# A change to a kernel

A Trainium2 kernel in raw Bass. Each change is traced through the code before it is run; then its result is given, and at the end why.

## The inputs

The reference program's inputs, by name, type and shape:

~~~text
x: float32 [16, 256, 128]
ctx_1024: float32 [16, 64, 128]
mask_BxS2_bf1: bool [16, 64]
L0_xattn_Wq: float32 [1024, 128]
L0_xattn_Wkv: float32 [2048, 128]
L0_xattn_Wout: float32 [128, 1024]
L0_xattn_b_out: float32 [128]
L0_ffn_Wqkv: float32 [6, 128, 3072]
L0_ffn_q_scale: float32 [6, 64]
L0_ffn_k_scale: float32 [6, 64]
L0_ffn_Wo: float32 [6, 1024, 128]
L0_ffn_ln_g: float32 [6, 128]
L0_ffn_ln_b: float32 [6, 128]
L0_ffn_W1: float32 [6, 128, 682]
L0_ffn_b1: float32 [6, 682]
L0_ffn_W2: float32 [6, 341, 128]
L0_ffn_b2: float32 [6, 128]
L1_xattn_projection: float32 [32, 128]
L1_ffn_clip_x: float32 [1]
L1_ffn_clip_down: float32 [1]
L1_ffn_w_gate: float32 [352, 128]
L1_ffn_w_up: float32 [352, 128]
L1_ffn_w_down: float32 [128, 352]
L2_xattn_Wk1: float32 [128, 128]
L2_xattn_Wq1: float32 [128, 128]
L2_xattn_Wv1: float32 [128, 128]
L2_xattn_Wk2: float32 [128, 128]
L2_xattn_Wq2: float32 [128, 128]
L2_xattn_Wv2: float32 [128, 128]
L2_xattn_W1: float32 [128, 128]
L2_xattn_b1: float32 [128]
L2_xattn_W2: float32 [128, 128]
L2_xattn_b2: float32 [128]
L2_xattn_gamma: float32 [128]
L2_xattn_beta: float32 [128]
L2_ffn_W_fc: float32 [512, 128]
L2_ffn_ln_w: float32 [512]
L2_ffn_ln_b: float32 [512]
L2_ffn_W_proj: float32 [128, 512]
L3_xattn_W: float32 [128, 128]
L3_xattn_b: float32 [128]
L3_ffn_Ws: float32 [128, 8]
L3_ffn_bs: float32 [8]
L3_ffn_W1: float32 [8, 128, 512]
L3_ffn_b1: float32 [8, 512]
L3_ffn_W2: float32 [8, 512, 128]
L3_ffn_b2: float32 [8, 128]
~~~

## The kernel

This version passes the check below. Parts that the changes do not touch are left out, as marked.

~~~python
from contextlib import ExitStack
import numpy as np
import concourse.bass as bass
from concourse import mybir
F32 = mybir.dt.float32
BF16 = mybir.dt.bfloat16
I32 = mybir.dt.int32
U8 = mybir.dt.uint8
ALU = mybir.AluOpType
ACT = mybir.ActivationFunctionType
AX_X = mybir.AxisListType.X
BATCH, SEQ, DIM = 16, 256, 128
DEPTH, WINDOW, HALF = 6, 32, 341
CTX = 64
TILES = BATCH * SEQ // 128
PASS_TOK = 512
PASS_TILES = PASS_TOK // 128
PASSES = BATCH * SEQ // PASS_TOK
HEADS, HEAD_DIM = 16, 64
INNER = HEADS * HEAD_DIM
GROUP = 8
# ... lines 22 to 26 left out
        self.engine, self.semaphore, self.count = engine, semaphore, 0
# ... lines 28 to 51 left out
        last = vector.scalar_tensor_tensor(out, work, 1.5, out, ALU.add, ALU.mult)
# ... lines 53 to 56 left out
    engine.nop(nofuse=True)
def over(ap, shape):
    return ap.unsqueeze(len(ap.shape)).broadcast_to(shape)
# ... lines 60 to 63 left out
    chain.wait()
    for t in range(PASS_TILES):
        chain.mark(nc.vector.bn_aggr(mv[:, t, :], stats[:, t, :]))
    chain.wait()
    chain.link(nc.vector.tensor_scalar(var[:, 0, :], mv[:, :, 1], eps, None, ALU.add))
    chain.link(rsqrt(nc.vector, chain, var[:, 1, :], var[:, 0, :], var[:, 2, :]))
    for t in range(PASS_TILES):
        last = nc.vector.tensor_scalar(out(t), source(t), mv[:, t, 0:1], var[:, 1, t:t + 1], ALU.subtract, ALU.mult)
        if t < PASS_TILES - 1:
            chain.mark(last)
    return last
def cross_attention(nc, x_all, ident, dram, s_all, kept):
    w_vo_next, rot_dram = kept["w_vo"], kept["rot_dram"]
    SCALE = HEAD_DIM ** -0.5
    MASKED = 3e38
    N = 2 * TILES
    PASS_CHUNKS = 2 * PASS_TILES
    with ExitStack() as ctx:
        def sb(name, shape, dt=F32):
            return ctx.enter_context(nc.sbuf_tensor("x_" + name, shape, dt))
        used = []
        def sem(name):
            used.append(ctx.enter_context(nc.semaphore("x_" + name)))
            return used[-1]
        bank = [ctx.enter_context(nc.psum_tensor(f"x_bank{i}", [128, 512], F32)) for i in range(8)]
        score_bank, unit_bank, mix_bank, prob_bank, x_bank = bank[0:2], bank[2:4], bank[4:6], bank[6], bank[7]
        fold_bank = (bank[4], bank[5], bank[0], bank[1], bank[4], bank[5], bank[6], bank[7])
# ... lines 91 to 97 stand in the diff
        rot_const = w_k_flat[:, 0:512].rearrange("p (a n d) -> p a n d", a=2, n=4)
        head_scale = w_q_flat[:, 0:DEPTH * 256].rearrange("p (l n d) -> p l n d", l=DEPTH, n=4)
# ... lines 100 to 108 stand in the diff
        g = sb("g", [128, 2, 2, HEADS, CTX])
        vo = sb("vo", [128, 2, 2, PAIRS, DIM])
        score = sb("score", [128, 2, GROUP, CTX])
        stat = sb("stat", [128, 2, 3, GROUP])
        prob = sb("prob", [128, 2, GROUP, CTX])
        prob_t = sb("prob_t", [128, 2, 4, 128])
        s_stats, s_mv, s_var = sb("s_stats", [128, TILES, 6]), sb("s_mv", [128, TILES, 2]), sb("s_var", [128, 3, TILES])
# ... lines 116 to 122 stand in the diff
        prob_made, prob_turned, prob_t_made = sem("prob_made"), sem("prob_turned"), sem("prob_t_made")
        mixed, added = sem("mixed"), sem("added")
        const_in, rot_made, kept_in = sem("const_in"), sem("rot_made"), sem("kept_in")
        rot_out = [sem(f"rot_out{b}") for b in range(2)]
        next_in, next_folded, next_made, band_made = sem("next_in"), sem("next_folded"), sem("next_made"), sem("band_made")
        ctx.callback(clear, nc, used)
        block = ctx.enter_context(nc.Block())
        def x_tile(t):
            return x_all[:, DIM * t:DIM * t + DIM]
        @block.sync
        def _(sp):
            def load_x(p):
                at = slice(PASS_TOK * p, PASS_TOK * p + PASS_TOK)
                sp.dma_start(x_all[:, at], dram["x"][:, at]).then_inc(x_in[p], 16)
            sp.dma_start(w_k[:, :, :], dram["x_Wk"]).then_inc(w_k_in, 16)
            for n in range(2):
                half = slice(64 * n, 64 * n + 64)
                sp.dma_start(w_q[half, :, n, :], dram["x_Wq"][half, :, :]).then_inc(w_q_in, 16)
            load_x(0)
            sp.dma_start(ctx_t[:, :], dram["ctx_t"]).then_inc(ctx_in, 16)
            sp.dma_start(mask_in[:, :], dram["mask"]).then_inc(mask_arrived, 16)
            sp.dma_start(w_v[:, :, :], dram["x_Wv"]).then_inc(w_v_in, 16)
# ... lines 145 to 151 stand in the diff
            sp.dma_start(rot_const, dram["rot"]).then_inc(const_in, 16)
            sp.dma_start(head_scale, dram["qk_scale"]).then_inc(const_in, 16)
            sp.dma_start(band_in[:, :, :], dram["band"]).then_inc(const_in, 16)
            sp.wait_ge(fold_made, 8)
            sp.dma_start(w_v[:, :, :], dram["Wv_t"][0:PAIRS].rearrange("b p n -> p b n")).then_inc(next_in, 16)
            for n in range(2):
                half = slice(64 * n, 64 * n + 64)
                sp.dma_start(w_out[half, :, n, :], dram["Wo"][0:PAIRS].rearrange("b p n -> p b n")[half]).then_inc(next_in, 16)
            def first_of(name):
                return dram[name][0:1]
            sp.dma_start(kept["ctx_1"][:, :, 0:DIM], dram["ctx_rows"]).then_inc(kept_in, 16)
            sp.dma_start(kept["w_qk"][:, :, :], first_of("Wqk").rearrange("a p n d -> (a p) n d")).then_inc(kept_in, 16)
            sp.dma_start(kept["ln_cols"][:, :], first_of("cols").rearrange("a p n -> (a p) n")[:, 0:2]).then_inc(kept_in, 16)
            sp.dma_start(kept["w_1"][:, :], first_of("W1").rearrange("a p n -> (a p) n")).then_inc(kept_in, 16)
            sp.dma_start(kept["cols"][:, :], first_of("cols").rearrange("a p n -> (a p) n")[:, 2:8]).then_inc(kept_in, 16)
            sp.dma_start(kept["w_2"][:, :, :], first_of("W2").rearrange("a p n d -> (a p) n d")).then_inc(kept_in, 16)
            for layer in range(DEPTH):
                sp.wait_ge(rot_made, layer + 1)
                sp.dma_start(rot_dram[layer], rot_part[layer % 2]).then_inc(rot_out[layer % 2], 16)
            sp.wait_ge(rot_out[0], 16 * (DEPTH // 2))
            sp.wait_ge(rot_out[1], 16 * (DEPTH // 2))
            sp.dma_start(kept["rot"][:, :, :, :].rearrange("p a n d -> p (a n d)"), rot_dram[0]).then_inc(kept_in, 16)
            sp.wait_ge(kept_in, 112)
        @block.gpsimd
# ... lines 176 to 184 stand in the diff
            pool.wait_ge(band_made, 1)
            for layer in range(DEPTH):
                if layer > 0:
                    pool.wait_ge(rot_made, layer)
                if layer >= 2:
                    pool.wait_ge(rot_out[layer % 2], 16 * (layer // 2))
                nc.gpsimd.tensor_tensor(rot_part[layer % 2].rearrange("p (a n d) -> p a n d", a=2, n=4), rot_const,
                                        head_scale[:, layer].unsqueeze(1).broadcast_to([128, 2, 4, 64]), ALU.mult).then_inc(rot_made, 1)
        @block.tensor
        def _(pe):
            def turn_x(p):
                pe.wait_ge(normed, p + 1)
                if p == 1:
                    pe.wait_ge(fold_made, 8)
                for t in range(PASS_TILES):
                    last = nc.tensor.transpose(x_bank[:, 128 * t:128 * t + 128], xn[:, p % 2, 128 * t:128 * t + 128], ident[:, :])
                last.then_inc(x_turned, 1)
            def fold(n):
                if n == 0:
                    pe.wait_ge(w_k_in, 16)
                    pe.wait_ge(w_q_in, 32)
                    pe.wait_ge(zeroed, 2)
                if n == 4:
                    pe.wait_ge(w_v_in, 16)
                    pe.wait_ge(w_out_in, 32)
                    pe.wait_ge(zeroed, 4)
# ... lines 211 to 219 left out
            def unit(p, u):
                n = 8 * p + u
                if n >= 2:
                    pe.wait_ge(unit_made, n - 1)
                to = unit_bank[n % 2]
                if u < 4:
                    if p == 0:
                        pe.wait_ge(ctx_in, 16)
                        pe.wait_ge(fold_made, u + 1)
                    for h in range(4):
                        last = nc.tensor.matmul(to[:, 128 * h:128 * h + 128], fold_q[:, 2 * u + h // 2, h % 2, :], ctx_t[:, 2 * CTX * p:2 * CTX * p + 2 * CTX], start=True, stop=True)
                else:
                    b, q = (u - 4) // 2, u % 2
                    if p == 0:
                        pe.wait_ge(fold_made, 6 + 2 * q)
                    at = CTX * (2 * p + b)
                    for n in range(2):
                        last = nc.tensor.matmul(to[64 * n:64 * n + 64, :], ctx_t[:, at:at + CTX], fold_v[:, n, 4 * q:4 * q + 4, :], start=True, stop=True)
                last.then_inc(unit_done, 1)
            def scores(j):
                t, half = j // 2, j % 2
                p, b = t // PASS_TILES, (t % PASS_TILES) // 2
                if t % PASS_TILES == 0 and half == 0:
                    pe.wait_ge(xn_t_made, p + 1)
                if t % PASS_TILES == 0:
                    pe.wait_ge(unit_made, 8 * p + 2 * half + 2)
                if j < 2:
                    pe.wait_ge(fold_made, 3 + j)
# ... lines 248 to 254 stand in the diff
            def turn_prob(j):
                pe.wait_ge(prob_made, j + 1)
                if j >= 1:
                    pe.wait_ge(prob_t_made, j)
                else:
                    pe.wait_ge(fold_made, 7)
                for b in range(4):
                    last = nc.tensor.transpose(prob_bank[:, 128 * b:128 * b + 128], prob[:, j % 2, 2 * b:2 * b + 2, :].rearrange("p a c -> p (a c)"), ident[:, :])
                last.then_inc(prob_turned, 1)
            def mix(j):
                t, half = j // 2, j % 2
                p, batch = t // PASS_TILES, (t % PASS_TILES) // 2
                pe.wait_ge(prob_t_made, j + 1)
                pe.wait_ge(unit_made, 8 * p + 8)
                if half == 0 and t >= 2:
                    pe.wait_ge(added, t - 1)
                to = mix_bank[t % 2][:, 0:DIM]
                if half == 0:
                    nc.tensor.matmul(to, ones[:, :], b_out[:, :], start=True, stop=False)
                for b in range(4):
                    last = nc.tensor.matmul(to, prob_t[:, j % 2, b, :], vo[:, p % 2, batch, 4 * half + b, :], start=False, stop=(half == 1 and b == 3))
                last.then_inc(mixed, 1)
            def fold_next(b):
                if b == 0:
                    pe.wait_ge(next_in, 48)
                if b < 2:
# ... lines 281 to 283 left out
                to = (unit_bank + score_bank)[b]
                for k in range(2):
                    last = nc.tensor.matmul(to[:, 256 * k:256 * k + 256], w_v[:, 2 * b + k, :], w_out[:, 2 * b + k, :, :], start=True, stop=True)
                last.then_inc(next_folded, 1)
            pe.wait_ge(consts, 2)
# ... lines 289 to 293 left out
            pe.wait_ge(mask_made, 3)
            for i in range(N + 3):
# ... lines 296 to 298 left out
                if i == 0:
# ... lines 300 to 303 left out
                    pe.wait_ge(b_in, 16)
# ... lines 305 to 315 left out
        def _(dve):
            chain = Chain(dve, own_v)
# ... lines 318 to 335 left out
            def soften(j):
                dve.wait_ge(scores_done, j + 1)
                if j >= 2:
                    dve.wait_ge(prob_made, j - 1)
                source = score_bank[j % 2][:, :].rearrange("p (h c) -> p h c", c=CTX)
                chain.link(nc.vector.tensor_reduce(stat[:, j % 2, 0, :], source, AX_X, ALU.max))
                nc.vector.tensor_tensor(score[:, j % 2, :, :], source, over(stat[:, j % 2, 0, :], [128, GROUP, CTX]), ALU.subtract).then_inc(lowered, 1)
            def weigh(j):
                dve.wait_ge(exped, j + 1)
                chain.link(nc.vector.tensor_reduce(stat[:, j % 2, 1, :], score[:, j % 2, :, :], AX_X, ALU.add))
                chain.link(nc.vector.reciprocal(stat[:, j % 2, 2, :], stat[:, j % 2, 1, :]))
                if j >= 2:
                    dve.wait_ge(prob_turned, j - 1)
                nc.vector.tensor_tensor(prob[:, j % 2, :, :], score[:, j % 2, :, :], over(stat[:, j % 2, 2, :], [128, GROUP, CTX]), ALU.mult).then_inc(prob_made, 1)
            def add(t):
                dve.wait_ge(mixed, 2 * t + 2)
                nc.vector.tensor_tensor(x_tile(t), x_tile(t), mix_bank[t % 2][:, 0:DIM], ALU.add).then_inc(added, 1)
            def stats_of_sum(t):
                dve.wait_ge(added, t + 1)
                chain.link(nc.vector.bn_stats(s_stats[:, t, :], x_tile(t)))
                chain.mark(nc.vector.bn_aggr(s_mv[:, t, :], s_stats[:, t, :]))
            def normalise_sum(t):
                nc.vector.tensor_scalar(s_all[:, DIM * t:DIM * t + DIM], x_tile(t), s_mv[:, t, 0:1], s_var[:, 1, t:t + 1], ALU.subtract, ALU.mult)
            take_stats(0)
            deviations(slice(0, PASS_TILES), mv, var)
            normalise_x(0)
            dve.wait_ge(mask_arrived, 16)
            nc.vector.tensor_copy(mask_f[:, :], mask_in[:, :]).then_inc(mask_made, 1)
# ... lines 364 to 370 stand in the diff
                if 1 <= i <= N:
                    weigh(i - 1)
                if i < N:
                    soften(i)
                if i < PASSES - 2:
                    take_stats(i + 2)
                if i == PASSES - 2:
                    deviations(slice(PASS_TILES, TILES), mv, var)
                if p + 1 < PASSES and slot == (6 if p == 0 else 4):
                    normalise_x(p + 1)
                if i >= 5 and i % 2 and i <= N + 3:
                    t = (i - 5) // 2
                    add(t)
                    stats_of_sum(t)
                    if t % PASS_TILES == PASS_TILES - 1:
                        deviations(slice(t - PASS_TILES + 1, t + 1), s_mv, s_var)
                if i >= 12 and slot >= 4:
                    normalise_sum(PASS_TILES * ((i - 12) // PASS_CHUNKS) + slot - 4)
        @block.scalar
        def _(act):
            def fold_copy(n):
                act.wait_ge(folded, n + 1)
                source = fold_bank[n][:, :]
                if n < 4:
                    at, source = fold_q[:, 2 * n:2 * n + 2, :, :], source.rearrange("p (b n d) -> p b n d", b=2, n=2)
                else:
                    at, source = fold_v[:, :, 2 * (n - 4):2 * (n - 4) + 2, :], source.rearrange("p (b n d) -> p n b d", b=2, n=2)
# ... lines 398 to 453 left out
def shifted_layers(nc, x_all, ident, ident_bf, dram, kept, following):
# ... lines 455 to 461 left out
    with ExitStack() as ctx:
        def sb(name, shape, dt=F32):
            return ctx.enter_context(nc.sbuf_tensor("f_" + name, shape, dt))
        used = []
        def sem(name):
            used.append(ctx.enter_context(nc.semaphore("f_" + name)))
            return used[-1]
        bank = [ctx.enter_context(nc.psum_tensor(f"f_bank{i}", [128, 512], F32)) for i in range(8)]
        Q, K, V, T, S, P, Y, F = range(8)
# ... lines 471 to 486 left out
        score = sb("score", [128, 2, GROUP, 64])
        prob = sb("prob", [128, 2, GROUP, 64])
        stat = sb("stat", [128, 2, 3, GROUP])
# ... lines 490 to 500 left out
        zeroed, off_zeroed, k_t_cleared, following_in = sem("zeroed"), sem("off_zeroed"), sem("k_t_cleared"), sem("following_in")
# ... lines 502 to 505 left out
        own_v = sem("own_vector")
# ... lines 507 to 543 left out
        def _(sp):
            def rows(name, layer):
                return dram[name][bass.ds(layer, 1)].rearrange("a p n -> (a p) n")
            def load_qk(g, layer):
                source = dram["Wqk"][bass.ds(layer, 1)].rearrange("a p n d -> (a p) n d")
# ... lines 549 to 562 left out
            def load_w_2(layer):
                sp.dma_start(w_2[:, :, :], dram["W2"][bass.ds(layer, 1)].rearrange("a p n d -> (a p) n d")).then_inc(w_2_in, 16)
# ... lines 565 to 573 left out
            sp.wait_ge(zeroed, 2)
# ... lines 575 to 671 left out
            for name, to in following["loads"]:
                sp.dma_start(to, dram[name]).then_inc(following_in, 16)
# ... lines 674 to 965 left out
        def _(dve):
            chain = Chain(dve, own_v)
            nc.vector.memset(xs_t[:, :, :], 0.0).then_inc(zeroed, 1)
            nc.vector.memset(wo_pair[:, :, :], 0.0).then_inc(zeroed, 1)
# ... lines 970 to 977 left out
            def rotate(p, t, g, n, part):
                i = 2 * t + g
                slot, half = 2 * (t % 2) + g, t % 2
                c_tab = rot[:, half, 2 * n, :].unsqueeze(1).broadcast_to([128, GROUP, HEAD_DIM])
                s_tab = rot[:, half, 2 * n + 1, :].rearrange("p (s d) -> p s d", s=2).unsqueeze(1).broadcast_to([128, GROUP, 2, 32])
                if part == 0:
# ... lines 984 to 988 left out
                    source = flat((Q, K)[n]).rearrange("p (h d) -> p h d", h=GROUP)
                    nc.vector.tensor_tensor(rot_a[:, slot, n, :].rearrange("p (h d) -> p h d", h=GROUP), source, c_tab, ALU.mult)
                else:
                    swapped = flat((Q, K)[n]).rearrange("p (h s d) -> p h s d", h=GROUP, s=2)[:, :, ::-1, :]
                    nc.vector.tensor_tensor(rot_b[:, g, n, :].rearrange("p (h s d) -> p h s d", h=GROUP, s=2), swapped, s_tab, ALU.mult).then_inc((q_rotated, k_rotated)[n], 1)
            def length(p, t, g):
                dve.wait_ge(q_squared, count(p, 2 * t + g))
                nc.vector.tensor_reduce(sums[:, g, :], squares[:, g, :, :].rearrange("p n (h d) -> p (n h) d", h=GROUP), AX_X, ALU.add).then_inc(lengths, 1)
# ... lines 997 to 1018 left out
            def highest(p, t, g):
# ... lines 1020 to 1022 left out
                nc.vector.tensor_tensor(score[:, g, :, :], flat(S).rearrange("p (h c) -> p h c", c=64),
                                        over(stat[:, g, 0, :], [128, GROUP, 64]), ALU.subtract).then_inc(shifted, 1)
# ... lines 1025 to 1209 left out
        def _(pool):
# ... lines 1211 to 1231 left out
            def scale(p, t, g):
# ... lines 1233 to 1236 left out
                heads = rot_a[:, slot, :, :].rearrange("p n (h d) -> p (n h) d", h=GROUP)
                nc.gpsimd.tensor_tensor(heads, heads, over(norm[:, 16 * g:16 * g + 16], [128, 16, HEAD_DIM]), ALU.mult).then_inc(qk_normed, 1)
            def weigh(p, t, g):
# ... lines 1240 to 1242 left out
                nc.gpsimd.tensor_tensor(prob[:, g, :, :], score[:, g, :, :], over(stat[:, g, 2, :], [128, GROUP, 64]), ALU.mult).then_inc(prob_made, 1)
# ... lines 1244 to 1294 left out
        def _(act):
            act.wait_ge(zeroed, 2)
# ... lines 1297 to 1503 left out
def kernel_attention_and_ffn(nc, x_all, s_all, ident, dram, given):
# ... lines 1505 to 1511 left out
    KV_ROUNDS = -(-BATCH // KV_SLOTS)
    with ExitStack() as ctx:
        def sb(name, shape, dt=F32):
            return ctx.enter_context(nc.sbuf_tensor("k_" + name, shape, dt))
        used = []
        def sem(name):
            used.append(ctx.enter_context(nc.semaphore("k_" + name)))
            return used[-1]
# ... lines 1520 to 1522 left out
        phi_k = sb("phi_k", [CTX, BATCH, M])
        kvz = sb("kvz", [M, BATCH, DIM + 1])
# ... lines 1525 to 1533 left out
        diag, ones, out_scale = sb("diag", [128, 128]), sb("ones", [128, 128]), sb("out_scale", [128, 128])
# ... lines 1535 to 1541 left out
        consts, own_v = sem("consts"), sem("own_vector")
# ... lines 1543 to 1561 left out
        def _(pool):
            nc.gpsimd.memset(plus[:, :], ROUND).then_inc(consts, 1)
            nc.gpsimd.memset(minus[:, :], -ROUND).then_inc(consts, 1)
            for p in range(Q, PASSES):
                nc.gpsimd.tensor_tensor(of_pass(x_all, p), of_pass(x_all, p), of_pass(s_all, p), ALU.add).then_inc(pool_added, 1)
            nc.gpsimd.memset(ctx_1[:, :, DIM:DIM + 1], 1.0).then_inc(consts, 1)
            nc.gpsimd.memset(ones[:, :], 1.0).then_inc(consts, 1)
# ... lines 1569 to 1573 left out
        def _(pe):
            def values(r):
# ... lines 1576 to 1578 left out
                for b in range(KV_SLOTS * r, min(BATCH, KV_SLOTS * r + KV_SLOTS)):
# ... lines 1580 to 1640 left out
            for b in range(BATCH):
                last = nc.tensor.matmul(bank[2][0:CTX, M * b:M * b + M], ctx_t[:, CTX * b:CTX * b + CTX], proj[:, :], start=True, stop=True)
            last.then_inc(k_done, 1)
            pe.wait_ge(consts, 4)
# ... lines 1645 to 1647 left out
            for k in range(2 * K):
                to = tile(bank[k // 4], k % 4)
                last = nc.tensor.transpose(to, w_gu[:, k, :], ident[:, :])
                if k % 4 == 3 or k == 2 * K - 1:
                    last.then_inc(w_turned, 1)
            for k in range(K):
                to = tile(bank[1], 2 + k) if k < 2 else tile(bank[3], 0)
                last = nc.tensor.transpose(to, w_d[:, 128 * k:128 * k + 128], ident[:, :])
                if k > 0:
                    last.then_inc(w_turned, 1)
            nc.tensor.matmul(tile(bank[3], 1), ones[:, :], diag[:, :], start=True, stop=True).then_inc(d_spread, 1)
# ... lines 1659 to 1673 left out
        def _(dve):
            chain = Chain(dve, own_v)
# ... lines 1676 to 1729 left out
            def add_out(p):
                dve.wait_ge(downed, p + 1)
                tiles = [128, PASS_TILES, 128]
                nc.vector.tensor_tensor(y[:, p % 2, :].rearrange("p (t n) -> p t n", n=128), bank[p % 2][:, :].rearrange("p (t n) -> p t n", n=128),
                                        out_scale[:, :].unsqueeze(1).broadcast_to(tiles), ALU.mult).then_inc(y_made, 1)
# ... lines 1735 to 1785 left out
        def _(act):
            def norm(k, p, source, to):
                act.wait_ge(rooted[k], p // Q + 1)
                for t in range(PASS_TILES):
                    at = PASS_TILES * p + t
                    last = nc.scalar.activation(tile(to, t), tile(source, t), ACT.Identity, bias=shift[:, k, at:at + 1], scale=var[:, k, 1, at:at + 1])
# ... lines 1792 to 1806 left out
            def copy_values(r):
                act.wait_ge(kv_done, r + 1)
                n = min(BATCH - KV_SLOTS * r, KV_SLOTS)
# ... lines 1810 to 1861 left out
            act.wait_ge(consts, 2)
# ... lines 1863 to 1888 left out
def two_attentions(nc, x_all, ident, ident_bf, dram, given, following):
# ... lines 1890 to 1898 left out
    with ExitStack() as ctx:
        def sb(name, shape, dt=F32):
            return ctx.enter_context(nc.sbuf_tensor("a_" + name, shape, dt))
        used = []
        def sem(name):
            used.append(ctx.enter_context(nc.semaphore("a_" + name)))
            return used[-1]
# ... lines 1906 to 1934 left out
        first_in, rest_in, causal_made, beta_made, own_v = sem("first_in"), sem("rest_in"), sem("causal_made"), sem("beta_made"), sem("own_vector")
# ... lines 1936 to 1954 left out
        def _(sp):
            for i, name in enumerate(W_NAMES):
                sp.dma_start(w[:, i, :], dram[name]).then_inc(first_in if i < 5 else rest_in, 16)
                if i == 2:
                    sp.dma_start(causal_in[:, :], dram["causal"]).then_inc(first_in, 16)
            sp.dma_start(rows[:, :, :], dram["a_rows"]).then_inc(rest_in, 16)
            sp.dma_start(cols[:, :], dram["a_cols"]).then_inc(rest_in, 16)
            sp.dma_start(next_w[:, 0, :], dram["g_fc"]).then_inc(next_in, 16)
            sp.dma_start(next_w[:, 1, :], dram["g_proj"]).then_inc(next_in, 16)
            sp.dma_start(following["affine"][:, :, :], dram["g_affine"]).then_inc(next_in, 16)
        @block.tensor
        def _(pe):
# ... lines 1967 to 1997 left out
            def scores(p):
# ... lines 1999 to 2004 left out
                for t in (1, 3, 0, 2):
                    size = 128 * (t % 2 + 1)
                    to = (bank[0] if t % 2 else bank[1])[:, size * (t // 2):size * (t // 2) + size]
                    at = SEQ * (t // 2)
                    nc.tensor.matmul(to, tile(q1[:, p % Q, :], t), k1[:, p % Q, at:at + size], start=True, stop=False, skip_group_check=True)
                    last = nc.tensor.matmul(to[:, size - 128:size], ident_bf[:, :], causal[:, :], start=False, stop=True, skip_group_check=True)
# ... lines 2011 to 2150 left out
        def _(pool):
            tiles = [128, PASS_TILES, 128]
            def row(i):
                return rows[:, i, :].unsqueeze(1).broadcast_to(tiles)
            def by_tile(ap):
                return ap.rearrange("p (t n) -> p t n", n=128)
            def scale_and_shift(norm, p, beta):
# ... lines 2158 to 2162 left out
                source, to = by_tile(hat[:, p % Q, :]), by_tile(n[:, p % Q, :])
                nc.gpsimd.tensor_tensor(to, source, row(GAMMA), ALU.mult).then_inc(n_scaled, 1)
                pool.wait_ge(n_scaled, 3 * Q * (p // Q) + Q * (norm - 1) + p % Q // (2 if norm == 3 and p >= Q else 1) + 1)
                nc.gpsimd.tensor_tensor(to, to, beta, ALU.add).then_inc(n_made, 1)
# ... lines 2167 to 2170 left out
            for g in range(GROUPS):
                for i in range(Q):
                    scale_and_shift(1, Q * g + i, row(BETA))
                for i in range(Q):
                    scale_and_shift(2, Q * g + i, beta_b2[:, :].unsqueeze(1).broadcast_to(tiles))
# ... lines 2176 to 2178 left out
        def _(dve):
            chain = Chain(dve, own_v)
# ... lines 2181 to 2268 left out
            def scale_and_shift(p):
                dve.wait_ge(hatted[3], p + 1)
                tiles = [128, PASS_TILES, 128]
                source, to = (ap.rearrange("p (t n) -> p t n", n=128) for ap in (hat[:, p % Q, :], n[:, p % Q, :]))
                chain.wait()
                dve.wait_ge(y3_made, p + 1)
                chain.link(nc.vector.tensor_tensor(to, source, rows[:, GAMMA, :].unsqueeze(1).broadcast_to(tiles), ALU.mult))
                chain.link(nc.vector.tensor_tensor(to, to, rows[:, BETA, :].unsqueeze(1).broadcast_to(tiles), ALU.add))
# ... lines 2277 to 2351 left out
        def _(act):
            def norm(k, p, source, to):
                act.wait_ge(rooted[k], p // Q + 1 + (1 if k == 0 and p > 0 else 0))
                for t in range(PASS_TILES):
                    at = PASS_TILES * (p % Q) + t
                    last = nc.scalar.activation(tile(to, t), tile(source, t), ACT.Identity, bias=shift[:, k, at:at + 1], scale=var[:, k, 1, at:at + 1])
# ... lines 2358 to 2501 left out
def ternary_ffn(nc, x_all, ident, dram, given, following):
# ... lines 2503 to 2506 left out
    with ExitStack() as ctx:
        def sb(name, shape, dt=F32):
            return ctx.enter_context(nc.sbuf_tensor("g_" + name, shape, dt))
        used = []
        def sem(name):
            used.append(ctx.enter_context(nc.semaphore("g_" + name)))
            return used[-1]
# ... lines 2514 to 2522 left out
        following_in, own_v = sem("following_in"), sem("own_vector")
# ... lines 2524 to 2534 left out
        def _(sp):
            for name, to in following["loads"]:
                sp.dma_start(to, dram[name]).then_inc(following_in, 16)
            sp.wait_ge(following_in, 16 * len(following["loads"]))
        @block.tensor
        def _(pe):
# ... lines 2541 to 2560 left out
            def turn_h(p):
                pe.wait_ge(normed_by_vector, p + 1)
                pe.wait_ge(normed_by_scalar, p + 1)
                for k in range(K):
                    if K * p + k >= 2:
                        pe.wait_ge(hn_t_made, K * p + k - 1)
                    to = bank[5 + k % 2]
                    for t in range(PASS_TILES):
                        last = nc.tensor.transpose(tile(to, t), h[:, p % 3, t, 128 * k:128 * k + 128], ident[:, :])
# ... lines 2570 to 2580 left out
        def _(dve):
            chain = Chain(dve, own_v)
# ... lines 2583 to 2590 left out
            def next_roots():
                chain.wait()
                at = slice(0, GROUP_TILES)
                to, spread, by = following["var"], following["mv"], following["shift"]
                chain.link(nc.vector.tensor_scalar(to[:, 0, :], spread[:, at, 1], 1e-5, None, ALU.add))
                chain.link(rsqrt(nc.vector, chain, to[:, 1, :], to[:, 0, :], to[:, 2, :]))
                chain.link(nc.vector.scalar_tensor_tensor(by[:, :], spread[:, at, 0], -1.0, to[:, 1, :], ALU.mult, ALU.mult))
# ... lines 2598 to 2680 left out
EXPERTS = 8
FF = 512
CHUNKS = FF // 128
CAPACITY = BATCH * SEQ // EXPERTS
TOP_BIT = 29
ROW = DIM + EXPERTS
def experts(nc, x_all, ident, dram, out, given):
    table = nc.dram_tensor("e_table", (TILES * 128, ROW), F32, kind="Internal").ap()
    chosen = nc.dram_tensor("e_chosen", (EXPERTS * CAPACITY,), I32, kind="Internal").ap()
    with ExitStack() as ctx:
# ... lines 2691 to 2693 left out
        b1 = ctx.enter_context(nc.sbuf_tensor("e_b1", [128, EXPERTS * CHUNKS], F32))
        b2 = ctx.enter_context(nc.sbuf_tensor("e_b2", [128, EXPERTS * DIM], F32))
        slots = ctx.enter_context(nc.sbuf_tensor("e_slots", [128, EXPERTS, CAPACITY // 128], I32))
        w_in = ctx.enter_context(nc.semaphore("e_w_in"))
        x_kept = ctx.enter_context(nc.semaphore("e_x_kept"))
        table_in = ctx.enter_context(nc.semaphore("e_table_in"))
        prob_in = ctx.enter_context(nc.semaphore("e_prob_in"))
        slots_in = ctx.enter_context(nc.semaphore("e_slots_in"))
        ctx.callback(clear, nc, [w_in, x_kept, table_in, prob_in, slots_in])
        attend_and_route(nc, x_all, ident, dram, out, prob, table, (w1, w2, b1, b2), w_in, x_kept, table_in, prob_in, given)
        choose(nc, dram, ident, prob, chosen, slots, slots_in)
        apply_experts(nc, ident, out, table, slots, (w1, w2, b1, b2), (w_in, x_kept, table_in, prob_in, slots_in))
def attend_and_route(nc, x_all, ident, dram, out, prob, table, weights, w_in, x_kept, table_in, prob_in, given):
    GROUPS = 2
    Q = PASSES // GROUPS
    GROUP_TILES = Q * PASS_TILES
    Y, R = 0, 1
    LAG = Q + 3
    with ExitStack() as ctx:
        def sb(name, shape, dt=F32):
            return ctx.enter_context(nc.sbuf_tensor("y_" + name, shape, dt))
        used = []
        def sem(name):
            used.append(ctx.enter_context(nc.semaphore("y_" + name)))
            return used[-1]
        x_bank, r_bank, proj_bank, s_bank, st_bank, o_bank_a, o_bank_b, route_bank = (
# ... lines 2720 to 2728 stand in the diff
        score_t = sb("score_t", [CTX, 2, PASS_TOK])
        stat = sb("stat", [128, 2, 3, PASS_TILES])
        rn, rn_t = sb("rn", [128, PASSES * PASS_TOK]), sb("rn_t", [128, 2, PASS_TOK])
        r_score = sb("r_score", [128, 2, PASS_TILES, EXPERTS])
        r_stat = sb("r_stat", [128, 2, 3, PASS_TILES])
        ones_set, own_v = sem("ones_set"), sem("own_vector")
        rooted = (sem("y_rooted"), sem("r_rooted"))
        tiles_normed = (sem("y_normed"), sem("r_normed"))
        x_turned, xn_t_made, proj_done, proj_made, s_done, s_lowered, s_exped, s_turned, s_t_made, o_done, x_added = (
            sem(i) for i in ("x_turned", "xn_t_made", "proj_done", "proj_made", "s_done", "s_lowered", "s_exped", "s_turned", "s_t_made", "o_done", "x_added"))
        r_turned, rn_t_made, r_done, r_lowered, r_exped, p_made = (
            sem(i) for i in ("r_turned", "rn_t_made", "r_done", "r_lowered", "r_exped", "p_made"))
        ctx.callback(clear, nc, used)
        block = ctx.enter_context(nc.Block())
        def of_pass(ap, p):
            return ap[:, PASS_TOK * p:PASS_TOK * p + PASS_TOK]
        def tile(ap, t):
            return ap[:, 128 * t:128 * t + 128]
        @block.sync
        def _(sp):
            for held, name in zip(weights, ("e_W1", "e_W2", "e_b1", "e_b2")):
                flat = held[:, :] if len(held.shape) == 2 else held[:, :, :] if len(held.shape) == 3 else held[:, :, :, :]
                sp.dma_start(flat, dram[name]).then_inc(w_in, 16)
            rows = table.rearrange("(p t) n -> p t n", t=TILES)
            for p in range(PASSES):
                sp.wait_ge(x_added, p + 1)
                sp.dma_start(of_pass(out, p), of_pass(x_all, p)).then_inc(x_kept, 16)
            for p in range(PASSES):
                sp.wait_ge(tiles_normed[R], p + 1)
                sp.dma_start(rows[:, PASS_TILES * p:PASS_TILES * (p + 1), 0:DIM], of_pass(rn, p).rearrange("p (t n) -> p t n", n=DIM)).then_inc(table_in, 16)
            sp.wait_ge(p_made, PASSES)
            sp.dma_start(rows[:, :, DIM:ROW], prob[:, :].rearrange("p (t n) -> p t n", n=EXPERTS)).then_inc(prob_in, 16)
            sp.wait_ge(table_in, 16 * PASSES)
# ... lines 2762 to 2767 stand in the diff
                pe.wait_ge(tiles_normed[Y], p + 1)
                pe.wait_ge(xn_t_made, p)
                for t in range(PASS_TILES):
                    last = nc.tensor.transpose(tile(x_bank, t), tile(xn[:, p % 2, :], t), ident[:, :])
                last.then_inc(x_turned, 1)
            def project(p):
                pe.wait_ge(xn_t_made, p + 1)
                pe.wait_ge(proj_made, p)
                nc.tensor.matmul(proj_bank[:, :], w[:, :], xn_t[:, p % 2, :], start=True, stop=True).then_inc(proj_done, 1)
            def scores(p):
                pe.wait_ge(proj_made, p + 1)
                pe.wait_ge(s_lowered, p)
                for t in range(PASS_TILES):
                    at = CTX * (2 * p + t // 2)
                    last = nc.tensor.matmul(s_bank[:, CTX * t:CTX * t + CTX], tile(proj_t[:, p % 2, :], t), ctx_t[:, at:at + CTX], start=True, stop=True)
                last.then_inc(s_done, 1)
            def turn_s(p):
                pe.wait_ge(s_exped, p + 1)
                pe.wait_ge(s_t_made, p)
                for t in range(PASS_TILES):
                    last = nc.tensor.transpose(st_bank[0:CTX, 128 * t:128 * t + 128], score[:, p % 2, t, :], ident[:, :])
                last.then_inc(s_turned, 1)
            def attend(p):
                pe.wait_ge(s_t_made, p + 1)
                if p >= 2:
                    pe.wait_ge(x_added, p - 1)
                for t in range(PASS_TILES):
                    last = nc.tensor.matmul(tile(o_bank[p % 2], t), tile(score_t[:, p % 2, :], t), ctx_rows[:, 2 * p + t // 2, 0:DIM], start=True, stop=True)
                last.then_inc(o_done, 1)
            def turn_r(p):
                pe.wait_ge(tiles_normed[R], p + 1)
                pe.wait_ge(rn_t_made, p)
                for t in range(PASS_TILES):
                    last = nc.tensor.transpose(tile(r_bank, t), tile(of_pass(rn, p), t), ident[:, :])
                last.then_inc(r_turned, 1)
            def route(p):
                pe.wait_ge(rn_t_made, p + 1)
                pe.wait_ge(r_lowered, p)
# ... lines 2806 to 2814 stand in the diff
                if 1 <= i <= PASSES:
                    scores(i - 1)
                if 2 <= i <= PASSES + 1:
                    turn_s(i - 2)
                if i < PASSES:
                    project(i)
                if LAG <= i < PASSES + LAG:
                    turn_r(i - LAG)
                if 2 <= i <= PASSES + 1:
                    attend(i - 2)
                if LAG < i:
                    route(i - LAG - 1)
        @block.vector
        def _(dve):
            chain = Chain(dve, own_v)
            def take_stats(p):
                at = PASS_TILES * p
                for t in range(PASS_TILES):
                    chain.mark(nc.vector.bn_stats(stats[:, at + t, :], tile(of_pass(x_all, p), t)))
                chain.wait()
                for t in range(PASS_TILES):
                    chain.mark(nc.vector.bn_aggr(mv[R][:, at + t, :], stats[:, at + t, :]))
            def roots(norm, g):
                chain.wait()
                at = slice(GROUP_TILES * g, GROUP_TILES * g + GROUP_TILES)
                chain.link(nc.vector.tensor_scalar(var[:, norm, 0, at], mv[norm][:, at, 1], 1e-5, None, ALU.add))
# ... lines 2841 to 2888 left out
        def _(act):
            def norm(k, p, to):
# ... lines 2891 to 2894 left out
                for t in range(PASS_TILES):
# ... lines 2896 to 2899 left out
                    last = nc.scalar.activation(tile(to, t), tile(of_pass(x_all, p), t), ACT.Identity, bias=by, scale=on)
# ... lines 2901 to 2948 left out
def choose(nc, dram, ident, prob, chosen, slots, slots_in):
# ... lines 2950 to 2952 left out
    with ExitStack() as ctx:
        def sb(name, shape, dt=F32):
            return ctx.enter_context(nc.sbuf_tensor("ec_" + name, shape, dt))
        used = []
        def sem(name):
            used.append(ctx.enter_context(nc.semaphore("ec_" + name)))
            return used[-1]
        bank = [ctx.enter_context(nc.psum_tensor(f"ec_bank{i}", [128, 512], F32)) for i in range(7)]
        ones, ones_bf, before = sb("ones", [128, 128]), sb("ones_bf", [128, 128], BF16), sb("before", [128, 128], BF16)
        prob_t, over_t = sb("prob_t", [128, COLUMNS]), sb("over_t", [128, COLUMNS])
        same, spread = sb("same", [128, EXPERTS]), sb("spread", [128, 128])
# ... lines 2964 to 2979 left out
        (own_v, own_pool, tables, counts_in, turned, prob_t_made, same_made, counted, distance_done, found, threshold_turned, above_counted, above_done,
         equal_marked, equal_ranked, masked, ranked, low_made, tile_numbered, tile_placed, row_placed, high_made, sorted_, place_made, chosen_out) = (
            sem(n) for n in ("own_vector", "own_pool", "tables", "counts_in", "turned", "prob_t_made", "same_made", "counted", "distance_done", "found",
# ... lines 2983 to 2986 left out
        def per_tile(ap):
            return ap.unsqueeze(1).broadcast_to(shape)
# ... lines 2989 to 2991 left out
        def _(sp):
            sp.dma_start(counts[:, :], dram["counts"]).then_inc(counts_in, 16)
# ... lines 2994 to 3001 left out
        def _(pool):
            nc.gpsimd.memset(ones[:, :], 1.0).then_inc(own_pool, 1)
# ... lines 3004 to 3015 left out
        def _(pe):
            def rank_all(bank, marks, done):
                nc.tensor.matmul(bank[:, 0:TILES * EXPERTS], before[:, :], marks[:, :, :].rearrange("p t n -> p (t n)"), start=True, stop=False)
                for t in range(TILES - 1):
                    last = nc.tensor.matmul(bank[:, EXPERTS * (t + 1):EXPERTS * TILES], ones_bf[:, :],
                                            marks[:, t, :].unsqueeze(1).broadcast_to([128, TILES - 1 - t, EXPERTS]), start=False, stop=t == TILES - 2)
# ... lines 3022 to 3030 left out
            nc.tensor.transpose(bank[6][:, 0:EXPERTS], attempt[0:EXPERTS, :].bitcast(F32).broadcast_to([EXPERTS, 128]), ident[0:EXPERTS, 0:EXPERTS]).then_inc(threshold_turned, 1)
            pe.wait_ge(tables, 1)
            pe.wait_ge(above_counted, 1)
            nc.tensor.matmul(bank[0][:, 0:EXPERTS], ones[:, :], above[:, :], start=True, stop=True).then_inc(above_done, 1)
# ... lines 3035 to 3048 left out
        def _(dve):
            chain = Chain(dve, own_v)
            chain.link(nc.vector.tensor_reduce(same[:, :], ident[:, :].rearrange("p (t n) -> p n t", n=EXPERTS), AX_X, ALU.add))
            nc.vector.tensor_scalar(spread[:, :].rearrange("p (t n) -> p t n", n=EXPERTS), same[:, :].unsqueeze(1).broadcast_to([128, PARTS, EXPERTS]),
# ... lines 3053 to 3099 left out
def apply_experts(nc, ident, out, table, slots, weights, ready):
# ... lines 3101 to 3104 left out
    with ExitStack() as ctx:
        def sb(name, shape, dt=F32):
            return ctx.enter_context(nc.sbuf_tensor("ea_" + name, shape, dt))
        used = []
        def sem(name):
            used.append(ctx.enter_context(nc.semaphore("ea_" + name)))
            return used[-1]
# ... lines 3112 to 3202 left out
        def _(dve):
            dve.wait_ge(w_in, 64)
            for e in range(EXPERTS):
# ... lines 3206 to 3209 left out
                nc.vector.tensor_tensor(rows[:, e % 2, :, :], o_bank[e % 2][:, :].rearrange("p (c n) -> p c n", n=DIM),
                                        b2[:, DIM * e:DIM * e + DIM].unsqueeze(1).broadcast_to([128, PARTS, DIM]), ALU.add).then_inc(bias_added, 1)
# ... lines 3212 to 3215 left out
def build(nc, arrays, out):
    with ExitStack() as ctx:
# ... lines 3218 to 3231 left out
        held = {"ctx_t": ctx.enter_context(nc.sbuf_tensor("ctx_t", [128, BATCH * CTX], F32)),
                "ctx_1": ctx.enter_context(nc.sbuf_tensor("ctx_1", [CTX, BATCH, DIM + 1], F32))}
# ... lines 3234 to 3247 left out
        with ExitStack() as last:
            for_y = given_to(last, "yg_", w=[128, DIM], b=[128, 1], ws=[128, EXPERTS], bs=[1, EXPERTS], mv=[128, TILES, 2], var=[128, 3, TILES // 2], shift=[128, TILES // 2])
            for_y["loads"] = (("y_W", for_y["w"][:, :]), ("y_b", for_y["b"][:, :]), ("e_Ws", for_y["ws"][:, :]), ("e_bs", for_y["bs"][:, :]))
# ... lines 3251 to 3255 left out
def constants():
# ... lines 3257 to 3274 left out
    band = np.tile(band, (1, 1, GROUP))
# ... lines 3276 to 3279 left out
def lay_out(i):
# ... lines 3281 to 3299 left out
    for k, (at, n) in enumerate(((0, 128), (128, 128), (256, 85))):
# ... lines 3301 to 3306 left out
    d["qk_scale"] = c(np.broadcast_to(four[None], (128, 6, 4, HEAD_DIM)))
    ctx = f["ctx_1024"]
    d["ctx_t"] = c(ctx.reshape(BATCH * CTX, DIM).T)
    d["ctx_rows"] = c(ctx.transpose(1, 0, 2))
    d["mask"] = c(f["mask_BxS2_bf1"].reshape(1, BATCH * CTX)).view(np.uint8)
# ... lines 3312 to 3317 left out
    d["x_b"] = c(f["L0_xattn_b_out"].reshape(1, DIM))
# ... lines 3319 to 3324 left out
    d["q_clips"] = c(np.broadcast_to(np.concatenate([f["L1_ffn_clip_x"], f["L1_ffn_clip_down"]]), (128, 2)))
    for n in ("Wk1", "Wq1", "Wv1", "Wk2", "Wq2", "Wv2", "W1", "W2"):
        d["a_" + n] = c(f["L2_xattn_" + n])
    d["a_rows"] = c(np.broadcast_to(np.stack([f["L2_xattn_gamma"], f["L2_xattn_beta"], f["L2_xattn_b2"]]), (128, 3, DIM)))
# ... lines 3329 to 3340 left out
    d["e_b2"] = c(np.broadcast_to(f["L3_ffn_b2"].reshape(1, EXPERTS * DIM), (128, EXPERTS * DIM)))
    d["k_proj"] = c(f["L1_xattn_projection"].T)
    return d
def kernel(**inputs):
# ... lines 3345 to 3353 left out
    return np.ascontiguousarray(y.transpose(1, 0, 2)).reshape(BATCH, SEQ, DIM)
~~~

## The check

Each version is built for the chip and then run in the instruction-level simulator with its race detector on. The run must end, and the outputs must be finite and agree with the reference within bounds. A version can fail by a data race, a semaphore race, a deadlock, NaN or inf, wrong values, a read of memory that it has not written, or a refusal by the build. The simulator fills memory that was never written with NaN and refuses most reads of bytes that still belong to an earlier tile. The race detector takes semaphore waits and drains, with what follows from them, as order. Queue order serves between TensorE's matmuls and transposes, except in the row-tile case below; on another engine it does not order a compute instruction's write after an earlier compute instruction's read, whatever the distance. It also counts as data races, when nothing orders them, two engines on one PSUM bank and 32-partition quadrant, reads included; two matmuls from different row tiles of one tiling mode into one bank and quadrant; and two Pool instructions in which different Q7 cores both read or both write the same 16 partitions, the cores being counted from each operand's start partition. A wait on an engine's compute instruction covers its earlier compute instructions. Most reads of SBUF or PSUM bytes last written under another tensor's name are refused, padding included.

## Change 1, to the kernel above

~~~diff
--- before.py
+++ after.py
@@ -91,7 +91,7 @@
         w_q, w_k, w_v, w_out = sb("w_q", [128, PAIRS, 2, DIM]), sb("w_k", [128, PAIRS, DIM]), sb("w_v", [128, PAIRS, DIM]), sb("w_out", [128, PAIRS, 2, DIM])
         fold_q = sb("fold_q", [128, PAIRS, 2, DIM])
         fold_v = sb("fold_v", [128, 2, PAIRS, DIM])
-        b_out = sb("b_out", [1, DIM])
+        b_out = sb("b_out", [128, DIM])
         ctx_t = kept["ctx_t"]
         band_in = sb("band_in", [128, 2, 512])
         w_k_flat, w_q_flat = w_k[:, :, :].rearrange("p b n -> p (b n)"), w_q[:, :, :, :].rearrange("p b n d -> p (b n d)")
@@ -100,9 +100,9 @@
         rot_part = (w_k_flat[:, 512:1024], w_q_flat[:, 1536:2048])
         mask_in = sb("mask_in", [1, BATCH * CTX], U8)
         mask_f = sb("mask_f", [1, BATCH * CTX])
-        mask_b = sb("mask_b", [1, BATCH, CTX], BF16)
-        ones = sb("ones", [1, 128])
-        ones_b = sb("ones_b", [1, 128], BF16)
+        mask_b = sb("mask_b", [128, BATCH, CTX], BF16)
+        ones = sb("ones", [128, 128])
+        ones_b = sb("ones_b", [128, 128], BF16)
         stats, mv, var = sb("stats", [128, TILES, 6]), sb("mv", [128, TILES, 2]), sb("var", [128, 3, TILES])
         xn = sb("xn", [128, 2, PASS_TOK])
         xn_t = sb("xn_t", [128, 2, PASS_TOK])
@@ -116,7 +116,7 @@
         x_in = [sem(f"x_in{p}") for p in range(PASSES)]
         w_k_in, w_q_in, ctx_in, w_v_in, w_out_in, b_in, mask_arrived = (
             sem(n) for n in ("w_k_in", "w_q_in", "ctx_in", "w_v_in", "w_out_in", "b_in", "mask_arrived"))
-        consts, zeroed, mask_made, own_v = sem("consts"), sem("zeroed"), sem("mask_made"), sem("own_vector")
+        consts, zeroed, mask_made, own_v, cleared = sem("consts"), sem("zeroed"), sem("mask_made"), sem("own_vector"), sem("cleared")
         folded, fold_made, unit_done, unit_made = sem("folded"), sem("fold_made"), sem("unit_done"), sem("unit_made")
         normed, x_turned, xn_t_made = sem("normed"), sem("x_turned"), sem("xn_t_made")
         scores_done, lowered, exped = sem("scores_done"), sem("lowered"), sem("exped")
@@ -145,7 +145,8 @@
             for n in range(2):
                 half = slice(64 * n, 64 * n + 64)
                 sp.dma_start(w_out[half, :, n, :], dram["x_Wout"][half, :, :]).then_inc(w_out_in, 16)
-            sp.dma_start(b_out[:, :], dram["x_b"]).then_inc(b_in, 16)
+            sp.wait_ge(cleared, 1)
+            sp.dma_start(b_out[0:1, :], dram["x_b"]).then_inc(b_in, 16)
             for p in range(1, PASSES):
                 load_x(p)
             sp.wait_ge(fold_made, 4)
@@ -176,9 +177,14 @@
         def _(pool):
             nc.gpsimd.memset(ones[:, :], 1.0).then_inc(consts, 1)
             nc.gpsimd.memset(ones_b[:, :], 1.0).then_inc(consts, 1)
+            pool.wait_ge(consts, 2)
             for w in (w_q, w_out):
                 nc.gpsimd.memset(w[0:64, :, 1, :], 0.0).then_inc(zeroed, 1)
                 nc.gpsimd.memset(w[64:128, :, 0, :], 0.0).then_inc(zeroed, 1)
+            pool.wait_ge(zeroed, 4)
+            nc.gpsimd.memset(b_out[:, :], 0.0).then_inc(cleared, 1)
+            pool.wait_ge(cleared, 1)
+            nc.gpsimd.memset(mask_b[:, :, :], 0.0).then_inc(cleared, 1)
             pool.wait_ge(zeroed, 4)
             pool.wait_ge(const_in, 48)
             nc.gpsimd.tensor_copy(kept["band"][:, :, :], band_in[:, :, :]).then_inc(band_made, 1)
@@ -248,7 +254,7 @@
                 else:
                     pe.wait_ge(lowered, j - 1)
                 to = score_bank[j % 2]
-                nc.tensor.matmul(to[:, :], ones_b[:, :], mask_b[:, 2 * p + b, :].unsqueeze(1).broadcast_to([1, GROUP, CTX]), start=True, stop=False)
+                nc.tensor.matmul(to[:, :], ones_b[:, :], mask_b[:, 2 * p + b, :].unsqueeze(1).broadcast_to([128, GROUP, CTX]), start=True, stop=False)
                 at = 128 * (t % PASS_TILES)
                 nc.tensor.matmul(to[:, :], xn_t[:, p % 2, at:at + 128], g[:, p % 2, b, GROUP * half:GROUP * half + GROUP, :],
                                  start=False, stop=True).then_inc(scores_done, 1)
@@ -364,7 +370,8 @@
             dve.wait_ge(mask_made, 1)
             nc.vector.tensor_scalar(mask_f[:, :], mask_f[:, :], 1.0, MASKED, ALU.subtract, ALU.mult).then_inc(mask_made, 1)
             dve.wait_ge(mask_made, 2)
-            nc.vector.tensor_copy(mask_b[:, :, :], mask_f[:, :].rearrange("a (b c) -> a b c", c=CTX)).then_inc(mask_made, 1)
+            dve.wait_ge(cleared, 2)
+            nc.vector.tensor_copy(mask_b[0:1, :, :], mask_f[:, :].rearrange("a (b c) -> a b c", c=CTX)).then_inc(mask_made, 1)
             take_stats(1)
             for i in range(N + 8):
                 p, slot = i // PASS_CHUNKS, i % PASS_CHUNKS
@@ -2720,9 +2727,10 @@
             ctx.enter_context(nc.psum_tensor(f"y_bank{i}", [128, 512], F32)) for i in range(8))
         o_bank = (o_bank_a, o_bank_b)
         w, b, ctx_t, ctx_rows, ws, bs = (given[n] for n in ("w", "b", "ctx_t", "ctx_1", "ws", "bs"))
-        ones = sb("ones", [1, 128])
+        ones = sb("ones", [128, 128])
         stats, mv = sb("stats", [128, TILES, 6]), (given["mv"], sb("r_mv", [128, TILES, 2]))
         var, shift = sb("var", [128, 2, 3, TILES]), sb("shift", [128, 2, TILES])
+        bias_rows, bias_set = sb("bias_rows", [128, EXPERTS]), sem("bias_set")
         xn, xn_t = sb("xn", [128, 2, PASS_TOK]), sb("xn_t", [128, 2, PASS_TOK])
         proj_t = sb("proj_t", [128, 2, PASS_TOK])
         score = sb("score", [128, 2, PASS_TILES, CTX])
@@ -2762,6 +2770,9 @@
         @block.gpsimd
         def _(pool):
             nc.gpsimd.memset(ones[:, :], 1.0).then_inc(ones_set, 1)
+            nc.gpsimd.memset(bias_rows[:, :], 0.0).then_inc(bias_set, 1)
+            pool.wait_ge(bias_set, 1)
+            nc.gpsimd.tensor_copy(bias_rows[0:1, :], bs[:, :]).then_inc(ones_set, 1)
         @block.tensor
         def _(pe):
             def turn_x(p):
@@ -2806,9 +2817,9 @@
                 for t in range(PASS_TILES):
                     s = route_bank[:, EXPERTS * t:EXPERTS * t + EXPERTS]
                     nc.tensor.matmul(s, tile(rn_t[:, p % 2, :], t), ws[:, :], start=True, stop=False)
-                    last = nc.tensor.matmul(s, ones[:, :], bs[:, :], start=False, stop=True)
+                    last = nc.tensor.matmul(s, ones[:, :], bias_rows[:, :], start=False, stop=True)
                 last.then_inc(r_done, 1)
-            pe.wait_ge(ones_set, 1)
+            pe.wait_ge(ones_set, 2)
             for i in range(PASSES + LAG + 1):
                 if i < PASSES:
                     turn_x(i)
~~~

### Trace

1. The hunks, in order.
- `b_out` grows from [1, DIM] to [128, DIM].
- `mask_b`, `ones` and `ones_b` grow to 128 partitions.
- New semaphore `cleared`.
- SP waits `cleared >= 1`, then loads `x_b` into `b_out[0:1, :]`.
- Pool gains `wait_ge(consts, 2)`, `wait_ge(zeroed, 4)`, a zero memset of `b_out`, `wait_ge(cleared, 1)` and a zero memset of `mask_b`; both memsets increment `cleared`.
- `scores`: the mask operand is broadcast to [128, GROUP, CTX].
- DVE waits `cleared >= 2`, then writes `mask_b[0:1]`.
- `attend_and_route`: `ones` becomes [128, 128]; new `bias_rows` [128, 8] and semaphore `bias_set`.
- Pool zeroes `bias_rows`, waits `bias_set >= 1`, copies `bs` into row 0 and increments `ones_set`.
- `route` reads `bias_rows`; PE waits `ones_set >= 2`.

2. Space and shapes. Bytes per partition do not change for the widened tensors: `b_out` 512, `mask_b` 16 × 64 × 2 = 2048, `ones` 512, `ones_b` 256. `bias_rows` adds 32. `scores` multiplies `ones_b` [128, 128] bf16 by a [128, 8, 64] bf16 view into 512 fp32 columns, one bank. `mix` multiplies [128, 128] by [128, 128]; `route` multiplies [128, 128] by [128, 8]. All operands lie in SBUF from partition 0. Pool touches SBUF only. Nothing printed gives grounds for a refusal.

3. Values. Each product is a sum over 128 rows with weight 1.0: row 0 holds the data, rows 1 to 127 hold 0.0. For the mask, row 0 is (m − 1) × 3e38, so 0 or about −3e38, finite in bf16 as before; adding 127 zeros leaves it unchanged. `start` and `stop` flags are untouched. Every row that the wider matmuls read is covered by a full-tensor memset, so the arithmetic is that of the old version provided the ordering holds.

4. Counts on `cleared`. Only Pool increments it: 1 after the `b_out` memset, 2 after the `mask_b` memset. Could `sp.wait_ge(cleared, 1)` be met by the wrong one? `pool.wait_ge(cleared, 1)` stands between the two, so the value 1 belongs to the `b_out` memset alone. The DMA into `b_out[0:1]` follows it, and `pe.wait_ge(b_in, 16)` (line 304, under `i == 0`) orders DMA and memset before the later `mix` calls. The loop lines that place `mix` are left out. For `mask_b`: memset, then `dve.wait_ge(cleared, 2)`, the copy that raises `mask_made` to 3, then `pe.wait_ge(mask_made, 3)`. The chain is complete. `sem` registers both new semaphores in `used` for clearing.

5. Deadlock? Pool reaches both `cleared` increments waiting only on its own `consts`, `zeroed` and `cleared`; its first foreign wait, `const_in >= 48`, comes afterwards. SP and DVE therefore pass their new waits. In `attend_and_route` Pool waits only on its own `bias_set`, and `ones_set` reaches 2. No cycle forms.

6. Pool neighbours in `cross_attention`. The check counts two Pool instructions as racing where different Q7 cores both write the same 16 partitions, cores being counted from each operand's start partition. `ones` and `ones_b` both start at 0: core k writes partitions 16k to 16k+15 in both, so they agree. The memset `w[64:128, :, 0, :]` starts at 64, so core 0 writes partitions 64 to 79, which core 4 now writes in `ones`. `pool.wait_ge(consts, 2)` separates them. The four `w` memsets pair 0:64 with 0:64 and 64:128 with 64:128, same start each. `b_out` again maps core 4 to 64 to 79, and the new `pool.wait_ge(zeroed, 4)` stands before it. `mask_b` follows the wait on `cleared`. The `band` copy over `[:, :, :]` starts at 0 like `mask_b`, and later 128-partition instructions do too. Each mismatch has its wait.

7. Do the new Pool waits create a semaphore race? `consts >= 2` and `zeroed >= 4` are the totals of Pool's increments. `pe.wait_ge(zeroed, 2)` keeps the same four unwaited increments from one engine as before; the diff alters none of them. `pe.wait_ge(consts, 2)` still covers both wider memsets.

8. Do the newly written partitions 1 to 127 overlap bytes in use by another tensor? The allocator reserves a tensor's bytes on all 128 partitions, so those rows belonged to the same tensors already. Each is written under its own name before a read. The memsets run at the start of their blocks; order against the preceding block's use of those addresses rests on the block boundary and `clear`, whose lines are left out. `bias_rows` is declared before `xn` and shifts later tensors by a small offset; each keeps its own writers.

9. The moved read of `bs`. Pool now reads it at once on block entry, with no DMA wait. Who wrote it? `for_y["loads"]` lists `("e_bs", for_y["bs"][:, :])`, and `ternary_ffn` issues `following["loads"]` on SP and ends with `sp.wait_ge(following_in, 16 * len(following["loads"]))`, which is 64 for four loads, the full count. The call that passes `for_y` as `following` is left out; `following["var"]`, `["mv"]` and `["shift"]` in `next_roots` match the keys of `for_y`. The Trainium skill, in "DMA: Bandwidth & Descriptors", states that only the full increment means the data has landed; this wait supplies it, in the earlier block. `attend_and_route` holds no semaphore for `w`, `b`, `ws` or `bs`, so its printed order for all of them comes from that wait and the boundary between blocks. The name `bs` is the same tensor for writer and reader.

10. Pool order in `attend_and_route`. The Trainium skill, in "GPSIMD Engine Reference", warns that consecutive Pool instructions are no barrier between cores. The copy writes partition 0 of `bias_rows` after the memset: `pool.wait_ge(bias_set, 1)` orders them. That wait is on the second memset and covers the first, so the `ones` increment takes `ones_set` to 1 before the copy takes it to 2. Both memsets start at partition 0 with 128 partitions; the copy reads and writes partition 0 through core 0. `pe.wait_ge(ones_set, 2)` precedes the whole PE loop, so `route(0)` at i = LAG + 1 = 8 through `route(7)` at i = 15 see finished operands.

11. PSUM. The bias matmuls move from operands of one row to the full 128 rows, matching their partners in each group. In `route`, t = 0 to 3 write columns 0:8 to 24:32, each group closed before the next `start=True`. In `mix` the bias matmul opens the group at half 0 as before. Banks and cross-engine waits are unchanged, and the mixed row sizes in one bank disappear.

12. Weighing. No printed line yields a race, an unwritten read or a cycle. The riskiest new accesses are Pool's early read of `bs`, closed by `sp.wait_ge(following_in, 64)` in the preceding block, and the 128-partition memsets beside `w[64:128]`, closed by `wait_ge(consts, 2)` and `wait_ge(zeroed, 4)`. The version is expected to pass.

Verdict before the run: it passes the check (chance of passing: 85 in 100).

### Result

The version passed the check.

## Why change 1 passed

A near version failed with a data race:

~~~text
RaceCondition: Serialization hazard (Pool instruction with Q7 core 4 writing SBUF partitions 64-79 then Pool instruction with Q7 core 0 writing SBUF partitions 64-79): the earlier instruction is Pool instruction #11 and engine Pool is only synchronized with Pool instructions through #9 when the current instruction issues; two Q7 cores both reading, or both writing, the same 16 SBUF partitions at the same time can corrupt data and hang the Pool engine (seen on trn2 hardware). Make the Pool engine wait for the earlier instruction's completion before it issues the current one.
Earlier instruction:
[cut]
~~~

From that version to this one:

~~~diff
--- before.py
+++ after.py
@@ -178,7 +178,9 @@
             nc.gpsimd.memset(ones[:, :], 1.0).then_inc(consts, 1)
             nc.gpsimd.memset(ones_b[:, :], 1.0).then_inc(consts, 1)
+            pool.wait_ge(consts, 2)
             for w in (w_q, w_out):
                 nc.gpsimd.memset(w[0:64, :, 1, :], 0.0).then_inc(zeroed, 1)
                 nc.gpsimd.memset(w[64:128, :, 0, :], 0.0).then_inc(zeroed, 1)
+            pool.wait_ge(zeroed, 4)
             nc.gpsimd.memset(b_out[:, :], 0.0).then_inc(cleared, 1)
             pool.wait_ge(cleared, 1)
~~~

The change widens `ones`, `ones_b`, `b_out` and `mask_b` to 128 partitions, so their Pool memsets (new for `b_out` and `mask_b`) reach partitions 64-79, which `w[64:128, :, 0, :]` also writes.

The deciding rule comes from the message and the check: two Q7 cores must not both write the same 16 partitions at once, with cores counted from each operand's start partition. A start-0 memset gives partitions 64-79 to core 4; a start-64 memset gives them to core 0. The bytes need not overlap.

The message names core 4 first and core 0 second, so in the printed order the pair is `ones` or `ones_b`, then `w_q[64:128, :, 0, :]`. `pool.wait_ge(consts, 2)` separates them. `pool.wait_ge(zeroed, 4)` guards the reverse order, `w_out[64:128, :, 0, :]` then `b_out[:, :]`; a version lacking only that wait is not shown. The Trainium skill's "GPSIMD Engine Reference" states that consecutive Pool instructions are no barrier between cores.

The `w` memsets also stood in the original kernel. There `ones` and `ones_b` were [1, 128] and touched partition 0 only, and the four `w` memsets pair equal starts. The hazard is real on trn2; the simulator pass settles nothing about the chip.

The trace in hindsight. The forecast was right. Step 6 decided it: it counted cores from the start partition, put core 0 against core 4 on partitions 64-79, and closed both orders with `wait_ge(consts, 2)` and `wait_ge(zeroed, 4)`, the two lines the near version lacks.

Steps 4, 8 and 9 rested on left-out lines: where `mix` is called, the block boundary with `clear`, and the call that passes `for_y` as `following`. Step 8's statement that the allocator reserves a tensor's bytes on all 128 partitions rested on no printed kernel line. The pass settles these doubts for the simulator, including Pool's unwaited read of `bs`.

To carry over. When a Pool operand's partition range is widened, compare it with each neighbouring Pool instruction that starts at a different partition, counting cores from each start. Where different cores write the same 16 partitions, even of different tensors, look for a completion wait between the two, before and after.
